# A change to a kernel

A Trainium2 kernel in Tile for eight cores. Each change is traced through the code before it is run; then its result is given, and at the end why.

## The inputs

From the reference program:

~~~python
kernel_name = 'mk_adaln_ffn_d1_seqx_r8_534d3f'
~~~

The reference program's inputs, by name, type and shape, before any split over the cores:

~~~text
x: bfloat16 [128, 32, 512]
cond_512: bfloat16 [128, 64]
L0_cond_weights: bfloat16 [4, 32, 32, 3]
L0_cond_biases: bfloat16 [4, 32]
L0_cond_mod_w: bfloat16 [4, 32, 64]
L0_cond_mod_b: bfloat16 [4, 32]
L0_ffn_gate_w: bfloat16 [16, 512]
L0_ffn_bias: bfloat16 [16]
L0_ffn_Wg: bfloat16 [16, 256, 512]
L0_ffn_Wu: bfloat16 [16, 256, 512]
L0_ffn_Wd: bfloat16 [16, 512, 256]
L0_ffn_Sg: bfloat16 [256, 512]
L0_ffn_Su: bfloat16 [256, 512]
L0_ffn_Sd: bfloat16 [512, 256]
~~~

## The kernel

This version passes the check below.

~~~python
from concourse import mybir
import concourse.bass as bass
from concourse.libnrt import PhysicalAddress, get_dma_mask_from_physical, logical_to_physical_core_id
A3 = ("core_a", "core_b", "hbm")
BF = mybir.dt.bfloat16
F32 = mybir.dt.float32
FR = mybir.dt.float32r
U32 = mybir.dt.uint32
AF = mybir.ActivationFunctionType
OP = mybir.AluOpType
AX = mybir.AxisListType
F16 = mybir.dt.float16
U16 = mybir.dt.uint16
I32 = mybir.dt.int32
PW = [1920, 1536, 1536, 1536]
def input_shard_spec():
    return {
        "x": (A3, None, None),
        "cond_512": (A3, None),
        "L0_ffn_Wg": (("core_a", "core_b"), "hbm", None),
        "L0_ffn_Wu": (("core_a", "core_b"), "hbm", None),
        "L0_ffn_Wd": (("core_a", "core_b"), "hbm", None),
        "L0_ffn_Sg": ("hbm", ("core_a", "core_b")),
        "L0_ffn_Su": ("hbm", ("core_a", "core_b")),
        "L0_ffn_Sd": (A3, None),
    }
def kernel(tc, ins, outs):
    nc = tc.nc
    PS = bass.MemoryType.PSUM
    S = 1.0 / float((32 * 9) ** 0.5)
    groups = [list(range(8))]
    with tc.tile_pool(name="w", bufs=1) as wp, \
         tc.tile_pool(name="dram", bufs=1, space=bass.MemoryType.DRAM) as dp, \
         tc.tile_pool(name="psA", bufs=4, space=PS) as psA:
        every = [wp.tile([128, 8, w], BF, name=f"every{i}") for i, w in enumerate(PW)]
        ident = wp.tile([128, 128], F32, name="ident")
        identb = wp.tile([128, 128], BF, name="identb")
        hTx = wp.tile([128, 2048], BF, name="hTx")
        xbt = wp.tile([128, 2048], BF, name="xbt")
        zb = [wp.tile([128, 1026], BF, name=f"zb{k}") for k in range(3)]
        hT = hTx[:].rearrange("p (t k) -> p t k", k=4)
        xb = xbt[:].rearrange("p (g l) -> p g l", g=4)
        idx1 = [wp.tile([128, 4, 32], U16, name=f"idx1{q}") for q in range(4)]
        idx2 = wp.tile([128, 16, 33], U16, name="idx2")
        cwd = dp.tile([16, 512], BF, name="cwd")
        cwT = wp.tile([16, 512], BF, name="cwT")
        ext = wp.tile([1, 2, 16], I32, name="ext")
        wdS = wp.tile([128, 8, 64], BF, name="wdS")
        ms = tc.manual_schedule(engines={mybir.EngineType.PE, mybir.EngineType.DVE, mybir.EngineType.Activation, mybir.EngineType.Pool})
        ms.__enter__()
        nc.vector.memset(ident[:], 1.0)
        nc.gpsimd.affine_select(out=ident[:], in_=ident[:], pattern=[[-1, 128]], base=0,
                                channel_multiplier=1, compare_op=OP.is_equal, fill=0.0)
        nc.vector.tensor_copy(identb[:], ident[:])
        pe = nc.tensor
        def cols(ap, n, o):
            return ap.shape_from_register(pe.shape_register(n % 4 * 2 + o)) if n else ap
        def width(ap, n, o):
            return ap.shape_from_register(pe.shape_register(8 + n % 12 * 2 + o)) if n else ap
        def wd(n, a):
            if n == 0:
                return every[0][:, :, 1792:1856] if a == 0 else wdS[:]
            i, j = divmod(n - 1, 4)
            return every[i][:, 2 * j:2 * j + 2, 1024 + a * 256:1280 + a * 256]
        def wgu(n, m, a, kt):
            if n == 0:
                return every[0][:, kt * 2 + a, 1536 + m * 128:1664 + m * 128]
            i, j = divmod(n - 1, 4)
            lo = m * 512 + kt * 128
            return every[i][:, 2 * j + a, lo:lo + 128]
        ring = []
        rk = [0]
        sk = [0]
        szt = []
        def nxt():
            rk[0] += 1
            return ring[rk[0] % 4]
        def gate_up(n, pool, x, between=None):
            res = []
            for a in range(2):
                pgu = []
                for m in range(2):
                    p = nxt()
                    for kt in range(4):
                        nc.tensor.matmul(cols(p[:], n, 0), wgu(n, m, a, kt), cols(x[:, :, kt], n, 1), start=(kt == 0), stop=(kt == 3))
                    pgu.append(p)
                if n:
                    sk[0] += 1
                    sg = pool.tile([128, 512], BF, name="sg", tag=("comp", "wsq", "mwT")[sk[0] % 3])
                else:
                    sg = szt[0][:, a]
                nc.scalar.activation(sg if n == 0 else sg[:], pgu[0][:], AF.Silu)
                res.append((sg, pgu[1]))
                if between and a == 0:
                    between()
            return res
        nc.vector.memset(hTx[:, 0:512], 0.0)
        hot = hTx[:, 0:512]
        for k in range(3):
            nc.gpsimd.memset(zb[k][:, 0:2], 0.0)
        with tc.tile_pool(name="c", bufs=1) as cp, \
             tc.tile_pool(name="psB", bufs=2, space=PS) as psB, \
             tc.tile_pool(name="psC", bufs=2, space=PS) as psC:
            pk = [0]
            def ps(dt=F32, shape=(128, 512)):
                pk[0] += 1
                if pk[0] % 3 == 0:
                    return psB.tile(list(shape), dt, name="pb", tag="b")
                return psA.tile(list(shape), dt, name="pa", tag="a")
            mwn = cp.tile([128, 64], BF, name="mwn")
            condn = cp.tile([16, 64], BF, name="condn")
            mbn = cp.tile([8, 4, 32], BF, name="mbn")
            wn = cp.tile([128, 4, 96], BF, name="wn")
            gwn = cp.tile([16, 512], BF, name="gwn")
            gbb = cp.tile([128, 16], BF, name="gbb")
            rawS = cp.tile([128, 2, 128], BF, name="rawS")
            rawSd = cp.tile([64, 256], BF, name="rawSd")
            raw = [cp.tile([128, 2, 512], BF, name=f"raw{e}", tag=f"raw{e}") for e in range(4)]
            rawd = [cp.tile([128, 2, 256], BF, name=f"rawd{e}", tag=f"rawd{e}") for e in range(4)]
            def wload(e, q):
                for m, nm in enumerate("gu"):
                    q.dma_start(out=raw[e][:, m, :], in_=ins["L0_ffn_W" + nm][e, :, :])
                q.dma_start(out=rawd[e][:], in_=ins["L0_ffn_Wd"][e, :, :].rearrange("(q p) i -> p q i", q=2))
            xv = ins["x"][:, :, :].rearrange("(g b) c l -> (b c) g l", g=4)
            nc.sync.dma_start(out=mwn[:], in_=ins["L0_cond_mod_w"][:, :, :].rearrange("l c k -> (l c) k"))
            nc.scalar.dma_start(out=condn[:], in_=ins["cond_512"][:, :])
            for q in range(4):
                (nc.sync, nc.scalar)[q % 2].dma_start(out=wn[32 * q:32 * q + 32, :, :],
                                                      in_=ins["L0_cond_weights"][:, :, :, :].rearrange("l o c k -> o l (c k)"))
            nc.gpsimd.dma_start(out=mbn[0:4, :, :], in_=ins["L0_cond_mod_b"][:, :].unsqueeze(1).to_broadcast([4, 4, 32]))
            nc.gpsimd.dma_start(out=mbn[4:8, :, :], in_=ins["L0_cond_biases"][:, :].unsqueeze(1).to_broadcast([4, 4, 32]))
            wload(0, nc.sync)
            nc.gpsimd.dma_start(out=rawS[:, 0, :], in_=ins["L0_ffn_Sg"][:, :])
            nc.gpsimd.dma_start(out=rawS[:, 1, :], in_=ins["L0_ffn_Su"][:, :])
            nc.gpsimd.dma_start(out=rawSd[:], in_=ins["L0_ffn_Sd"][:, :])
            for h in range(2):
                nc.sync.dma_start(out=xb[:, 2 * h:2 * h + 2], in_=xv[:, 2 * h:2 * h + 2])
            for e in range(1, 4):
                wload(e, nc.sync)
            nc.sync.dma_start(out=gwn[:], in_=ins["L0_ffn_gate_w"][:, :])
            nc.sync.dma_start(out=gbb[:], in_=ins["L0_ffn_bias"][:].unsqueeze(0).to_broadcast([128, 16]))
            warm = cp.tile([1, 1], F32, name="warm")
            nc.vector.memset(warm[:], 1.0)
            nc.scalar.sqrt(warm[:], warm[:])
            mine = [cp.tile([128, w], BF, name=f"mine{i}", tag=f"mine{i % 3}") for i, w in enumerate(PW)]
            def transposes(i):
                def one(blocks, lo, n, k):
                    pt = ps(BF, [128, 8, 128])
                    for j, src in enumerate(blocks):
                        nc.tensor.transpose(pt[:, j, :n], src, identb[0:n, 0:n])
                    dst = mine[i][:, lo:lo + len(blocks) * n].rearrange("p (j n) -> p j n", n=n)
                    if k:
                        nc.scalar.copy(dst, pt[:, :len(blocks), :n])
                    else:
                        nc.vector.tensor_copy(dst, pt[:, :len(blocks), :n])
                one([raw[i][:, m, k * 128:k * 128 + 128] for m in range(2) for k in range(4)], 0, 128, 1)
                one([rawd[i][:, q, a * 128:a * 128 + 128] for a in range(2) for q in range(2)], 1024, 128, 0)
                if i == 0:
                    one([rawS[:, m, :] for m in range(2)], 1536, 128, 0)
                    one([rawSd[:, a * 128:a * 128 + 128] for a in range(2)], 1792, 64, 0)
            def heat(n):
                p = ps()
                for _ in range(n):
                    nc.tensor.matmul(p[:], identb[:], hot, start=True, stop=True)
            heat(6)
            mask4 = cp.tile([128, 4], F32, name="mask4")
            nc.vector.tensor_reduce(out=mask4[:], in_=ident[:].rearrange("p (b c) -> p b c", b=4), axis=AX.X, op=OP.add)
            wv = wn[:].rearrange("p l (c k) -> p l k c", k=3)
            wsq = cp.tile([128, 4, 32, 3], F32, name="wsq", tag="wsq")
            ssq = cp.tile([128, 4, 32], F32, name="ssq")
            comp = cp.tile([128, 2, 6, 32], F32, name="comp", tag="comp")
            nc.gpsimd.memset(comp[:], 0.0)
            NB = cp.tile([128, 16, 128], F32, name="NB", tag="NB")
            W2 = cp.tile([128, 6, 128], FR, name="W2", tag="W2")
            def spread(dst, src, eng):
                for b in range(4):
                    o = dst[:, :, b * 32:b * 32 + 32]
                    if eng is nc.scalar:
                        nc.scalar.activation(o, src, AF.Copy, scale=mask4[:, b:b + 1])
                    else:
                        eng.tensor_scalar(out=o, in0=src, scalar1=mask4[:, b:b + 1], scalar2=None, op0=OP.mult)
            def composite(j, l, f):
                for kk, bl in enumerate((0.125, 0.375, 0.375, 0.125)):
                    sl = comp[:, j, kk:kk + 3, :]
                    nc.vector.scalar_tensor_tensor(out=sl, in0=wv[:, l], scalar=bl * f, in1=sl, op0=OP.mult, op1=OP.add)
            W1 = cp.tile([128, 4, 128], FR, name="W1", tag="W1")[:, 0:3]
            W4 = cp.tile([128, 6, 128], FR, name="W4", tag="W4")
            WQ = cp.tile([128, 4, 128], F32, name="WQ", tag="WQ")
            def flip(dst, j0, n, eng):
                pw = ps(F32, [128, 4, 128])
                for j in range(n):
                    nc.tensor.transpose(pw[:, j, :], NB[:, j0 + j, :], ident[:])
                if eng is nc.scalar:
                    nc.scalar.copy(dst, pw[:, 0:n, :])
                else:
                    nc.vector.tensor_copy(dst, pw[:, 0:n, :])
            pm = psC.tile([128, 512], F32, name="pm")
            pmb = pm[:].bitcast(BF)
            mwT = cp.tile([64, 4, 4, 32], BF, name="mwT", tag="mwT")
            condT = cp.tile([64, 16], BF, name="condT")
            mbT = cp.tile([128, 8], F32, name="mbT")
            nc.tensor.transpose(pmb[0:64, 0:128], mwn[:], identb[:])
            nc.tensor.transpose(pmb[0:64, 128:144], condn[:], identb[0:16, 0:16])
            nc.scalar.copy(mwT[:], pmb[0:64, 0:128].rearrange("k (l c) -> k l c", l=4).unsqueeze(2).to_broadcast([64, 4, 4, 32]))
            nc.vector.tensor_copy(condT[:], pmb[0:64, 128:144])
            def conv(taps):
                p = ps()
                for j, (w, r) in enumerate(taps):
                    nc.tensor.matmul(p[:], w, r, start=(j == 0), stop=(j == len(taps) - 1))
                return p
            spread(NB[:, 0:3], wv[:, 0], nc.vector)
            pst = psC.tile([128, 4, 4, 4], F32, name="pst", tag="pm")
            for l in range(4):
                nc.tensor.matmul(pst[:, l].rearrange("p g b -> p (g b)"), mwT[:, l].rearrange("k r c -> k (r c)"), condT[:], start=True, stop=True)
            nc.tensor.transpose(pmb[:, 256:264], mbn[:].rearrange("p a c -> p (a c)"), identb[0:8, 0:8])
            nc.vector.tensor_copy(mbT[:], pmb[:, 256:264])
            nc.scalar.activation(wsq[:].rearrange("p l c k -> p (l c k)"), wn[:].rearrange("p l f -> p (l f)"), AF.Square)
            stm = cp.tile([128, 4, 4, 4], F32, name="stm")
            st = cp.tile([128, 4, 4], F32, name="st")
            nc.vector.tensor_tensor(out=stm[:].rearrange("p l g b -> p (l g) b"), in0=pst[:].rearrange("p l g b -> p (l g) b"),
                                    in1=mask4[:].unsqueeze(1).to_broadcast([128, 16, 4]), op=OP.mult)
            nc.vector.tensor_reduce(out=st[:], in_=stm[:], axis=AX.X, op=OP.add)
            nc.vector.tensor_tensor(out=st[:], in0=st[:], in1=mbT[:, 0:4].unsqueeze(2).to_broadcast([128, 4, 4]), op=OP.add)
            G = range(4)
            B01 = [cp.tile([128, 2, 514], FR, name=f"B01{g}", tag=f"Ba{g}") for g in G]
            B2 = [cp.tile([128, 2, 514], FR, name=f"B2{g}", tag=f"B2{g}") for g in G]
            for t in B01 + B2:
                nc.gpsimd.memset(t[:, :, 0:514:513].bitcast(F32), 0.0)
            def scale_in(g):
                if g % 2:
                    nc.scalar.activation(B01[g][:, 0, 1:513], xb[:, g], AF.Identity, scale=st[:, 0, g:g + 1])
                else:
                    nc.vector.tensor_scalar(out=B01[g][:, 0, 1:513], in0=xb[:, g], scalar1=st[:, 0, g:g + 1], scalar2=None, op0=OP.mult)
            st2 = cp.tile([128, 4, 4], F32, name="st2")
            nc.vector.tensor_tensor(out=st2[:], in0=st[:], in1=st[:], op=OP.mult)
            flip(W1, 0, 3, nc.scalar)
            scale_in(0)
            scale_in(1)
            nc.vector.tensor_reduce(out=ssq[:], in_=wsq[:], axis=AX.X, op=OP.add)
            spread(NB[:, 3:7], ssq[:], nc.vector)
            spread(NB[:, 7:10], wv[:, 2], nc.gpsimd)
            transposes(0)
            flip(WQ[:], 3, 4, nc.scalar)
            heat(2)
            scale_in(2)
            scale_in(3)
            composite(0, 1, 2.0)
            pd = psC.tile([128, 4, 4], F32, name="pd", tag="pm")
            p1 = [conv([(W1[:, k, :], B01[g][:, 0, k:k + 512]) for k in range(3)]) for g in range(2)]
            for l in range(4):
                nc.tensor.matmul(pd[:, l, :], WQ[:, l, :], st2[:, l, :], start=True, stop=True)
            p1 += [conv([(W1[:, k, :], B01[g][:, 0, k:k + 512]) for k in range(3)]) for g in range(2, 4)]
            D = cp.tile([128, 4, 4], F32, name="D")
            nc.vector.tensor_scalar(out=D[:], in0=pd[:], scalar1=1e-8 / (S * S), scalar2=None, op0=OP.add)
            nc.scalar.sqrt(D[:], D[:])
            nc.vector.reciprocal(D[:], D[:])
            sc = cp.tile([128, 3, 4], F32, name="sc")
            bi = cp.tile([128, 3, 4], F32, name="bi")
            ed = cp.tile([128, 4], F32, name="ed")
            def tt(o, a, b, op=OP.mult):
                nc.vector.tensor_tensor(out=o, in0=a, in1=b, op=op)
            tt(sc[:, 0], D[:, 0], D[:, 1])
            tt(sc[:, 1], st[:, 1], st[:, 2])
            tt(sc[:, 2], D[:, 2], st[:, 3])
            nc.vector.tensor_scalar(out=bi[:, 0], in0=D[:, 1], scalar1=mbT[:, 4:5], scalar2=None, op0=OP.mult)
            nc.vector.tensor_scalar(out=bi[:, 1], in0=st[:, 2], scalar1=mbT[:, 5:6], scalar2=2.0, op0=OP.mult, op1=OP.mult)
            nc.vector.tensor_scalar(out=bi[:, 2], in0=st[:, 3], scalar1=mbT[:, 6:7], scalar2=None, op0=OP.mult)
            nc.vector.tensor_scalar(out=ed[:], in0=bi[:, 1], scalar1=-0.125, scalar2=None, op0=OP.mult)
            for b in range(4):
                nc.scalar.activation(W2[:, :, b * 32:b * 32 + 32], comp[:, 0], AF.Copy, scale=mask4[:, b:b + 1])
            cctx = tc.collective(replica_groups=groups, shared_outs=[e[:] for e in every], sems=4)
            cc = cctx.__enter__()
            def gather(i):
                if i:
                    transposes(i)
                cc.remote_dma_broadcast_einops(every[i][:], mine[i][:], remote_sem=cc.sems[i], repeat="R p f -> S p R f")
            gather(0)
            cnt = [0]
            def evac(out, p, scale, bias):
                cnt[0] += 1
                if cnt[0] % 2:
                    nc.scalar.activation(out, p, AF.Identity, bias=bias, scale=scale)
                else:
                    nc.vector.tensor_scalar(out=out, in0=p, scalar1=scale, scalar2=bias, op0=OP.mult, op1=OP.add)
            for g in G:
                evac(B01[g][:, 1, 1:513], p1[g][:], sc[:, 0, g:g + 1], bi[:, 0, g:g + 1])
            W3 = cp.tile([128, 3, 128], FR, name="W3", tag="W1")
            flip(W3[:], 7, 3, nc.scalar)
            composite(1, 3, 1.0)
            spread(NB[:, 10:16], comp[:, 1], nc.gpsimd)
            gather(1)
            nc.scalar.activation(warm[:], D[0:1, 0, 0:1], AF.Sigmoid)
            for g in G:
                b1 = B01[g][:, 1]
                for q in range(2):
                    p = conv([(W2[:, q, :], b1[:, 2:514]), (W2[:, 2 + q, :], b1[:, 1:513]), (W2[:, 4 + q, :], b1[:, 0:512])])
                    evac(B2[g][:, q, 1:513], p[:], sc[:, 1, g:g + 1], bi[:, 1, g:g + 1])
                bf = B2[g][:].rearrange("p a c -> p (a c)")[:, 1:1028:1025]
                nc.vector.tensor_scalar(out=bf, in0=bf.bitcast(F32), scalar1=ed[:, g:g + 1], scalar2=None, op0=OP.add)
            flip(W4[:, 0:3], 10, 3, nc.scalar)
            flip(W4[:, 3:6], 13, 3, nc.vector)
            gather(2)
            B3 = [cp.tile([128, 2, 514], FR, name=f"B3{g}", tag=f"Ba{g}") for g in G]
            for t in B3:
                nc.gpsimd.memset(t[:, :, 0:514:513].bitcast(F32), 0.0)
            for g in G:
                b2 = B2[g]
                p = conv([(W3[:, 1, :], b2[:, 0, 1:513]), (W3[:, 0, :], b2[:, 1, 0:512]), (W3[:, 2, :], b2[:, 1, 1:513])])
                evac(B3[g][:, 0, 1:513], p[:], sc[:, 2, g:g + 1], bi[:, 2, g:g + 1])
                p = conv([(W3[:, 0, :], b2[:, 0, 1:513]), (W3[:, 1, :], b2[:, 1, 1:513]), (W3[:, 2, :], b2[:, 0, 2:514])])
                evac(B3[g][:, 1, 1:513], p[:], sc[:, 2, g:g + 1], bi[:, 2, g:g + 1])
            gather(3)
            for i in range(4):
                cc.wait_inc(cc.sems[i], 16, acquire=[every[i][:]])
            cctx.__exit__(None, None, None)
            gwT = cp.tile([128, 4, 16], FR, name="gwT")
            pg = psC.tile([128, 512], F32, name="pg", tag="pm")
            pgb = pg[:].bitcast(BF)
            for kt in range(4):
                nc.tensor.transpose(pgb[:, kt * 16:kt * 16 + 16], gwn[:, kt * 128:kt * 128 + 128], identb[0:16, 0:16])
            nc.vector.tensor_copy(gwT[:].rearrange("p a b -> p (a b)"), pgb[:, 0:64])
            sig = cp.tile([128, 4, 16], F32, name="sig")
            score = cp.tile([128, 4, 20], F32, name="score")
            rest = cp.tile([128, 4, 20], F32, name="rest")
            picked = cp.tile([128, 4, 16], F32, name="picked")
            used = cp.tile([128, 4, 16], BF, name="used")
            cw = cp.tile([128, 4, 16], BF, name="cw")
            top = cp.tile([128, 4, 8], F32, name="top")
            nc.gpsimd.memset(score[:, :, 16:20], -1e30)
            nc.gpsimd.memset(idx2[:, :, 32:33], 0)
            tri = cp.tile([128, 128], BF, name="tri")
            nc.gpsimd.memset(tri[:], 1.0)
            nc.gpsimd.affine_select(out=tri[:], in_=tri[:], pattern=[[1, 128]], base=0, channel_multiplier=-1,
                                    compare_op=OP.is_gt, fill=0.0)
            io32 = cp.tile([128, 32], F16, name="io32")
            nc.gpsimd.iota(io32[:], pattern=[[1, 32]], base=0, channel_multiplier=0, allow_small_or_imprecise_dtypes=True)
            tval = cp.tile([128, 4], F32, name="tval")
            nc.gpsimd.iota(tval[:], pattern=[[256, 4]], base=0, channel_multiplier=2, allow_small_or_imprecise_dtypes=True)
            lane = cp.tile([128, 128], I32, name="lane", tag="wsq")
            nc.gpsimd.iota(lane[:], pattern=[[1, 128]], base=128, channel_multiplier=-1)
            R = cp.tile([128, 128], F16, name="R")
            m8 = cp.tile([128, 8], F32, name="m8")
            nc.gpsimd.memset(m8[:], 1.0)
            nc.gpsimd.affine_select(out=m8[:], in_=m8[:], pattern=[[-16, 8]], base=0, channel_multiplier=1,
                                    compare_op=OP.is_ge, fill=0.0)
            nc.gpsimd.affine_select(out=m8[:], in_=m8[:], pattern=[[16, 8]], base=15, channel_multiplier=-1,
                                    compare_op=OP.is_ge, fill=0.0)
            nc.vector.tensor_scalar(out=lane[:], in0=lane[:], scalar1=15, scalar2=None, op0=OP.bitwise_and)
            nc.vector.tensor_scalar(out=R[:], in0=lane[:], scalar1=0.0, scalar2=None, op0=OP.is_equal)
            nc.vector.tensor_copy(wdS[:], every[0][:, :, 1856:1920])
            ones = cp.tile([128, 128], BF, name="ones")
            nc.gpsimd.memset(ones[:], 1.0)
            hh = cp.tile([128, 4, 512], F32, name="hh", tag="NB")
            pl = psC.tile([128, 4, 16], F32, name="pl", tag="pm")
            def last_conv(g):
                p = conv([(W4[:, t, :], B3[g][:, t % 2, t // 2:t // 2 + 512]) for t in range(6)])
                evac(hh[:, g], p[:], D[:, 3, g:g + 1], mbT[:, 7:8])
            def to_tokens(g):
                pT = ps(F32, [128, 4, 128])
                for kt in range(4):
                    nc.tensor.transpose(pT[:, kt, :], hh[:, g, kt * 128:kt * 128 + 128], ident[:])
                hTr = cp.tile([128, 4, 128], FR, name="hTr", tag=f"raw{g}")
                nc.scalar.copy(hTr[:], pT[:])
                nc.vector.tensor_copy(hT[:, g * 128:g * 128 + 128, :].rearrange("p t k -> p k t"), pT[:])
                return hTr
            def logits(g, hTr):
                for kt in range(4):
                    nc.tensor.matmul(pl[:, g], hTr[:, kt, :], gwT[:, kt, :], start=(kt == 0), stop=(kt == 3))
            last_conv(0)
            last_conv(1)
            last_conv(2)
            hr = [to_tokens(0)]
            last_conv(3)
            hr.append(to_tokens(1))
            hr.append(to_tokens(2))
            logits(0, hr[0])
            logits(1, hr[1])
            hr.append(to_tokens(3))
            logits(2, hr[2])
            logits(3, hr[3])
            nc.scalar.activation(sig[:], pl[:], AF.Sigmoid)
            ring.extend(psA.tile([128, 512], F32, name=f"ring{k}", tag="a") for k in range(4))
            def combine_weights():
                tt(score[:, :, 0:16], sig[:], gbb[:].unsqueeze(1).to_broadcast([128, 4, 16]), OP.add)
                for g in G:
                    nc.vector.max(out=top[:, g, :], in_=score[:, g, 0:16])
                nc.vector.memset(top[:, :, 4:8], -1e30)
                den = cp.tile([128, 4], F32, name="den")
                nc.vector.tensor_reduce(out=den[:], in_=top[:, :, 0:4], axis=AX.X, op=OP.add)
                for g in G:
                    nc.vector.match_replace(out=rest[:, g], in_to_replace=top[:, g, :], in_values=score[:, g], imm_value=0.0)
                nc.vector.tensor_scalar(out=den[:], in0=den[:], scalar1=1e-20, scalar2=None, op0=OP.add)
                nc.vector.reciprocal(den[:], den[:])
                tt(picked[:], score[:, :, 0:16], rest[:, :, 0:16], OP.subtract)
                tt(cw[:], picked[:], den[:].unsqueeze(2).to_broadcast([128, 4, 16]))
                nc.vector.tensor_scalar(out=used[:], in0=picked[:], scalar1=0.0, scalar2=None, op0=OP.not_equal)
                pos = psC.tile([128, 4, 16], F32, name="pos", tag="pm")
                for g in G:
                    for q in range(g + 1):
                        nc.tensor.matmul(pos[:, g], tri[:] if q == g else ones[:], used[:, q], start=(q == 0), stop=(q == g))
                pcw = psC.tile([128, 1024], BF, name="pcw", tag="pm")
                for g in G:
                    nc.tensor.transpose(pcw[0:16, g * 128:g * 128 + 128], cw[:, g, :], identb[:])
                pn = psB.tile([128, 16], F32, name="pn", tag="b")
                for g in G:
                    nc.tensor.matmul(pn[0:1, :], ones[:, 0:1], used[:, g], start=(g == 0), stop=(g == 3))
                return pos, pcw, pn
            def heat_b(n):
                p = psB.tile([128, 512], F32, name="hb", tag="b")
                for _ in range(n):
                    nc.tensor.matmul(p[:], identb[:], hot, start=True, stop=True)
            chain = []
            szt.append(cp.tile([128, 4, 512], BF, name="szt", tag="NB"))
            gs = gate_up(0, wp, hT, lambda: chain.extend(combine_weights()))
            pos, pcw, pn = chain
            slot1 = cp.tile([128, 4, 16], F32, name="slot1")
            nc.vector.scalar_tensor_tensor(out=slot1[:], in0=pos[:], scalar=1.0, in1=used[:], op0=OP.add, op1=OP.mult)
            si = cp.tile([128, 64], I32, name="si")
            nc.vector.tensor_scalar(out=si[:], in0=slot1[:].rearrange("p g e -> p (g e)"), scalar1=-1.0, scalar2=None, op0=OP.add)
            sd = cp.tile([128, 64], I32, name="sd")
            sm = cp.tile([128, 64], I32, name="sm")
            nc.vector.tensor_scalar(out=sm[:], in0=si[:], scalar1=15, scalar2=None, op0=OP.bitwise_and)
            nc.vector.tensor_scalar(out=sd[:], in0=si[:], scalar1=4, scalar2=None, op0=OP.arith_shift_right)
            sdh = cp.tile([128, 16, 4], F16, name="sdh")
            smh = cp.tile([128, 16, 4], F16, name="smh")
            nc.vector.tensor_copy(smh[:].rearrange("p a i -> p (a i)"), sm[:])
            nc.vector.tensor_copy(sdh[:].rearrange("p a i -> p (a i)"), sd[:])
            nc.vector.tensor_copy(cwT[:], pcw[0:16, 0:512])
            nc.sync.dma_start(out=cwd[:], in_=cwT[:])
            tok16 = cp.tile([16, 512], F16, name="tok16", tag="rawd0")
            VE = cp.tile([128, 16, 4, 8], F16, name="VE", tag="rawd1")
            def lists(q):
                Bm = cp.tile([128, 16, 16], F16, name="Bm", tag=f"rawd{q % 2 + 2}")
                Bt = cp.tile([128, 16, 16], F16, name="Bt", tag=f"raw{q % 2 + 2}")
                A = cp.tile([128, 16, 32], F16, name="A", tag=f"raw{q % 2}")
                tt(Bm[:], smh[:, :, q:q + 1].to_broadcast([128, 16, 16]), io32[:, 0:16].unsqueeze(1).to_broadcast([128, 16, 16]), OP.is_equal)
                for g in G:
                    nc.scalar.activation(Bt[:, g * 4:g * 4 + 4].rearrange("p j c -> p (j c)"),
                                         Bm[:, g * 4:g * 4 + 4].rearrange("p j c -> p (j c)"), AF.Copy, scale=tval[:, g:g + 1])
                tt(A[:], sdh[:, :, q:q + 1].to_broadcast([128, 16, 32]), io32[:].unsqueeze(1).to_broadcast([128, 16, 32]), OP.is_equal)
                pi = psC.tile([128, 128], F32, name="pi", tag="pm")
                for k in range(4):
                    for g in G:
                        nc.tensor.matmul(pi[0:16, k * 32:k * 32 + 32], Bt[:, g * 4 + k], A[:, g * 4 + k], start=(g == 0), stop=(g == 3))
                nc.scalar.copy(tok16[:, q * 128:q * 128 + 128], pi[0:16, :])
                pr = psC.tile([128, 128], F32, name="pr", tag="pm")
                nc.tensor.matmul(pr[:], R[0:16, :], tok16[:, q * 128:q * 128 + 128], start=True, stop=True)
                nc.scalar.copy(idx1[q][:].rearrange("p e c -> p (e c)"), pr[:])
            heat_b(4)
            lists(0)
            lists(1)
            nc.vector.tensor_scalar(out=ext[:, 0], in0=pn[0:1, :], scalar1=1.0, scalar2=None, op0=OP.max)
            nact = cp.tile([1, 16], F32, name="nact")
            nc.vector.tensor_scalar(out=nact[:], in0=pn[0:1, :], scalar1=1.0, scalar2=255.0, op0=OP.min, op1=OP.mult)
            nc.vector.tensor_scalar(out=ext[:, 1], in0=nact[:], scalar1=1.0, scalar2=None, op0=OP.add)
            for g in G:
                tt(VE[:, :, g], slot1[:, g].unsqueeze(2).to_broadcast([128, 16, 8]), m8[:].unsqueeze(1).to_broadcast([128, 16, 8]))
            pv = psC.tile([128, 512], F32, name="pv", tag="pm")
            nc.tensor.matmul(pv[:], R[:], VE[:].rearrange("p e g c -> p (e g c)"), start=True, stop=True)
            nc.scalar.copy(idx2[:, :, 0:32], pv[:].rearrange("p (e c) -> p e c", e=16))
            lists(2)
            lists(3)
            z_s = [szt[0][:, 2 + a] for a in range(2)]
            for a in range(2):
                tt(z_s[a], gs[a][1][:], gs[a][0])
            ms.__exit__(None, None, None)
            every_o = every[0][:].rearrange("p r c -> p (r c)")[:, 0:14336].rearrange("p (g r c) -> p g r c", g=4, r=7)
            acc = [psB.tile([128, 512], F32, name=f"acc{g}", tag="b") for g in range(2)]
            acc += [psC.tile([128, 512], F32, name=f"acc{g}", tag="pm") for g in range(2, 4)]
            cwr = []
            for i in range(4):
                cwr.append(cp.tile([128, 2048], BF, name=f"cwr{i}", tag=f"B2{i}"))
                (nc.sync, nc.scalar)[i % 2].dma_start(out=cwr[i][:].rearrange("p (j t) -> p j t", j=4),
                                                      in_=cwd[i::4, :].unsqueeze(0).to_broadcast([128, 4, 512]))
            NU = 17
            LAST = 9
            def eid(n):
                return (n - 1) // 4 + (n - 1) % 4 * 4
            def extents(n):
                e = eid(n)
                c = pe.value_load(ext[0:1, 0, e:e + 1], min_val=1, max_val=512)
                v = pe.value_load(ext[0:1, 1, e:e + 1], min_val=1, max_val=256)
                pe.move_shape([pe.shape_register(n % 4 * 2), pe.shape_register(n % 4 * 2 + 1)], [[(1, c)], [(4, c)]])
                pe.move_shape([pe.shape_register(8 + n % 12 * 2), pe.shape_register(9 + n % 12 * 2)],
                              [[(1, v), (256, 2)], [(1, v), (PW[(n - 1) // 4], 2)]])
            def down(n, z, gs, aa=(0, 1)):
                for g in gs:
                    for a in aa:
                        nc.tensor.matmul(width(acc[g][:], n, 0), z[a][:, g * 128:g * 128 + 128], width(wd(n, a), n, 1),
                                         start=(n == 0 and a == 0), stop=(n == 0 and a == 1))
            def gather_in(n):
                x = cp.tile([128, 512, 4], BF, name="x", tag=f"Ba{n % 4}")
                nc.gpsimd.indirect_copy(x[:].rearrange("p t k -> p (t k)").bitcast(U32).rearrange("p (t k) -> p t k", k=2),
                                        hTx[:].bitcast(U32).rearrange("p (t k) -> p t k", k=2),
                                        idx1[(n - 1) // 4][:, (n - 1) % 4], i_know_this_is_slow=True)
                return x
            def spread_out(n):
                zt = cp.tile([128, 1032], BF, name="zt", tag=("W2", "W4")[n % 2])
                nc.gpsimd.indirect_copy(zt[:].bitcast(U32), zb[n % 3][:].bitcast(U32), idx2[:, eid(n)],
                                        i_know_this_is_slow=True)
                return zt
            ztag = ["mine0", "mine1", "mine2", "W1", "WQ", "raw0", "raw1", "raw2", "raw3"]
            def weigh(n, zt):
                zz = cp.tile([128, 2, 512], BF, name="zz", tag=ztag[n % 9])
                z = [zz[:, 0], zz[:, 1]]
                for a in range(2):
                    nc.vector.tensor_tensor(out=z[a], in0=zt[:].rearrange("p (t a) -> p t a", a=2)[:, 0:512, a],
                                            in1=cwr[(n - 1) // 4][:, (n - 1) % 4 * 512:(n - 1) % 4 * 512 + 512], op=OP.mult)
                return z
            zs = {0: z_s}
            xs = {}
            ms = tc.manual_schedule(engines={mybir.EngineType.PE, mybir.EngineType.DVE, mybir.EngineType.Pool})
            ms.__enter__()
            for n in range(1, 4):
                xs[n] = gather_in(n)
            down(0, zs[0], range(4), (0,))
            for n in range(1, NU):
                extents(n)
                res = gate_up(n, cp, xs.pop(n))
                zv = zb[n % 3][:].rearrange("p (t a) -> p t a", a=2)
                for a in range(2):
                    nc.vector.tensor_tensor(out=zv[:, 1:513, a], in0=res[a][1][:], in1=res[a][0][:], op=OP.mult)
                zt = spread_out(n)
                if n + 3 < NU:
                    xs[n + 3] = gather_in(n + 3)
                if n > 1:
                    zs[n - 1] = weigh(n - 1, prev)
                prev = zt
                if 2 < n <= LAST:
                    down(n - 2, zs.pop(n - 2), range(4))
            zs[NU - 1] = weigh(NU - 1, prev)
            mo = [cp.tile([128, 512], BF, name=f"mo{g}", tag=f"rawd{g}") for g in range(4)]
            for g in range(4):
                for n in sorted(zs)[1:]:
                    down(n, zs[n], [g])
                down(0, zs[0], [g], (1,))
                nc.vector.tensor_tensor(out=mo[g][:], in0=acc[g][:], in1=xb[:, g], op=OP.add)
            ms.__exit__(None, None, None)
            ov = outs[0][:, :, :].rearrange("(r g b) c l -> g (b c) r l", r=8, g=4)
            def route(arm, r):
                base = arm.logical - arm.logical % 8
                dst = logical_to_physical_core_id(base, arm.node_id_4)
                return PhysicalAddress.from_phys(dst), get_dma_mask_from_physical(
                    logical_to_physical_core_id(base + r, arm.node_id_4), dst)
            with tc.collective(replica_groups=groups, shared_outs=[every[0][:]], sems=4) as cc:
                for g in range(4):
                    for arm in tc.SwitchCoreId([mybir.EngineType.Pool, mybir.EngineType.SP]):
                        r = arm.logical % 8
                        if r:
                            pa, mask = route(arm, r)
                            cc.remote_dma(every_o[:, g, r - 1], mo[g][:], remote_sem=cc.sems[g], pid=pa.pnc,
                                          routing_id=pa.rid, dma_engine_mask=mask)
                        else:
                            n = sum(bin(route(arm, q)[1]).count("1") for q in range(1, 8))
                            if g == 0:
                                cc.wait_entry_barrier(synchronizes=[every[0][:]])
                            cc.wait_inc(cc.sems[g], n, acquire=[every_o[:, g]])
                            nc.sync.dma_start(out=ov[g][:, 0], in_=mo[g][:])
                            nc.sync.dma_start(out=ov[g][:, 1:8], in_=every_o[:, g])
~~~

## The check

Each version is built for the chip and then run in the instruction-level simulator with its race detector on. The run must end, and the outputs must be finite and agree with the reference within bounds. A version can fail by a data race, a semaphore race, a deadlock, NaN or inf, wrong values, a read of memory that it has not written, or a refusal by the build. The simulator fills memory that was never written with NaN and refuses most reads of bytes that still belong to an earlier tile. Tile gives a tile its slot at its first write; tiles of one tag take their slots in the order in which the code first writes them, while other ready work may be reordered; a deadlock over slots is found when the kernel is built.

## Change 1, to the kernel above

~~~diff
--- before.py
+++ after.py
@@ -1,5 +1,6 @@
 from concourse import mybir
 import concourse.bass as bass
+from concourse.dve_ops import TENSOR_TENSOR_REDUCE
 from concourse.libnrt import PhysicalAddress, get_dma_mask_from_physical, logical_to_physical_core_id
 A3 = ("core_a", "core_b", "hbm")
 BF = mybir.dt.bfloat16
@@ -55,6 +56,8 @@
         pe = nc.tensor
         def cols(ap, n, o):
             return ap.shape_from_register(pe.shape_register(n % 4 * 2 + o)) if n else ap
+        def vcols(ap, n, o):
+            return ap.shape_from_register(nc.vector.shape_register(n % 4 * 2 + o))
         def width(ap, n, o):
             return ap.shape_from_register(pe.shape_register(8 + n % 12 * 2 + o)) if n else ap
         def wd(n, a):
@@ -97,7 +100,7 @@
         nc.vector.memset(hTx[:, 0:512], 0.0)
         hot = hTx[:, 0:512]
         for k in range(3):
-            nc.gpsimd.memset(zb[k][:, 0:2], 0.0)
+            nc.gpsimd.memset(zb[k][:].bitcast(F32), 0.0)
         with tc.tile_pool(name="c", bufs=1) as cp, \
              tc.tile_pool(name="psB", bufs=2, space=PS) as psB, \
              tc.tile_pool(name="psC", bufs=2, space=PS) as psC:
@@ -167,7 +170,7 @@
             nc.vector.tensor_reduce(out=mask4[:], in_=ident[:].rearrange("p (b c) -> p b c", b=4), axis=AX.X, op=OP.add)
             wv = wn[:].rearrange("p l (c k) -> p l k c", k=3)
             wsq = cp.tile([128, 4, 32, 3], F32, name="wsq", tag="wsq")
-            ssq = cp.tile([128, 4, 32], F32, name="ssq")
+            ssq = cp.tile([128, 4, 32], F32, name="ssq", tag="ssq")
             comp = cp.tile([128, 2, 6, 32], F32, name="comp", tag="comp")
             nc.gpsimd.memset(comp[:], 0.0)
             NB = cp.tile([128, 16, 128], F32, name="NB", tag="NB")
@@ -404,6 +407,8 @@
                 pn = psB.tile([128, 16], F32, name="pn", tag="b")
                 for g in G:
                     nc.tensor.matmul(pn[0:1, :], ones[:, 0:1], used[:, g], start=(g == 0), stop=(g == 3))
+                nc.scalar.copy(cwT[:], pcw[0:16, 0:512])
+                nc.sync.dma_start(out=cwd[:], in_=cwT[:])
                 return pos, pcw, pn
             def heat_b(n):
                 p = psB.tile([128, 512], F32, name="hb", tag="b")
@@ -425,11 +430,9 @@
             smh = cp.tile([128, 16, 4], F16, name="smh")
             nc.vector.tensor_copy(smh[:].rearrange("p a i -> p (a i)"), sm[:])
             nc.vector.tensor_copy(sdh[:].rearrange("p a i -> p (a i)"), sd[:])
-            nc.vector.tensor_copy(cwT[:], pcw[0:16, 0:512])
-            nc.sync.dma_start(out=cwd[:], in_=cwT[:])
             tok16 = cp.tile([16, 512], F16, name="tok16", tag="rawd0")
             VE = cp.tile([128, 16, 4, 8], F16, name="VE", tag="rawd1")
-            def lists(q):
+            def hots(q):
                 Bm = cp.tile([128, 16, 16], F16, name="Bm", tag=f"rawd{q % 2 + 2}")
                 Bt = cp.tile([128, 16, 16], F16, name="Bt", tag=f"raw{q % 2 + 2}")
                 A = cp.tile([128, 16, 32], F16, name="A", tag=f"raw{q % 2}")
@@ -438,51 +441,52 @@
                     nc.scalar.activation(Bt[:, g * 4:g * 4 + 4].rearrange("p j c -> p (j c)"),
                                          Bm[:, g * 4:g * 4 + 4].rearrange("p j c -> p (j c)"), AF.Copy, scale=tval[:, g:g + 1])
                 tt(A[:], sdh[:, :, q:q + 1].to_broadcast([128, 16, 32]), io32[:].unsqueeze(1).to_broadcast([128, 16, 32]), OP.is_equal)
+                return Bt, A
+            def slots(q, ba):
+                Bt, A = ba
                 pi = psC.tile([128, 128], F32, name="pi", tag="pm")
                 for k in range(4):
                     for g in G:
                         nc.tensor.matmul(pi[0:16, k * 32:k * 32 + 32], Bt[:, g * 4 + k], A[:, g * 4 + k], start=(g == 0), stop=(g == 3))
                 nc.scalar.copy(tok16[:, q * 128:q * 128 + 128], pi[0:16, :])
+            def lanes(q):
                 pr = psC.tile([128, 128], F32, name="pr", tag="pm")
                 nc.tensor.matmul(pr[:], R[0:16, :], tok16[:, q * 128:q * 128 + 128], start=True, stop=True)
                 nc.scalar.copy(idx1[q][:].rearrange("p e c -> p (e c)"), pr[:])
             heat_b(4)
-            lists(0)
-            lists(1)
+            ba = [hots(0), hots(1)]
             nc.vector.tensor_scalar(out=ext[:, 0], in0=pn[0:1, :], scalar1=1.0, scalar2=None, op0=OP.max)
             nact = cp.tile([1, 16], F32, name="nact")
             nc.vector.tensor_scalar(out=nact[:], in0=pn[0:1, :], scalar1=1.0, scalar2=255.0, op0=OP.min, op1=OP.mult)
             nc.vector.tensor_scalar(out=ext[:, 1], in0=nact[:], scalar1=1.0, scalar2=None, op0=OP.add)
-            for g in G:
-                tt(VE[:, :, g], slot1[:, g].unsqueeze(2).to_broadcast([128, 16, 8]), m8[:].unsqueeze(1).to_broadcast([128, 16, 8]))
-            pv = psC.tile([128, 512], F32, name="pv", tag="pm")
-            nc.tensor.matmul(pv[:], R[:], VE[:].rearrange("p e g c -> p (e g c)"), start=True, stop=True)
-            nc.scalar.copy(idx2[:, :, 0:32], pv[:].rearrange("p (e c) -> p e c", e=16))
-            lists(2)
-            lists(3)
             z_s = [szt[0][:, 2 + a] for a in range(2)]
+            slots(0, ba[0])
+            heat_b(2)
+            lanes(0)
             for a in range(2):
                 tt(z_s[a], gs[a][1][:], gs[a][0])
-            ms.__exit__(None, None, None)
-            every_o = every[0][:].rearrange("p r c -> p (r c)")[:, 0:14336].rearrange("p (g r c) -> p g r c", g=4, r=7)
-            acc = [psB.tile([128, 512], F32, name=f"acc{g}", tag="b") for g in range(2)]
-            acc += [psC.tile([128, 512], F32, name=f"acc{g}", tag="pm") for g in range(2, 4)]
+            slots(1, ba[1])
+            lanes(1)
             cwr = []
             for i in range(4):
                 cwr.append(cp.tile([128, 2048], BF, name=f"cwr{i}", tag=f"B2{i}"))
-                (nc.sync, nc.scalar)[i % 2].dma_start(out=cwr[i][:].rearrange("p (j t) -> p j t", j=4),
+                nc.sync.dma_start(out=cwr[i][:].rearrange("p (j t) -> p j t", j=4),
                                                       in_=cwd[i::4, :].unsqueeze(0).to_broadcast([128, 4, 512]))
+            every_o = every[0][:].rearrange("p r c -> p (r c)")[:, 0:14336].rearrange("p (g r c) -> p g r c", g=4, r=7)
             NU = 17
-            LAST = 9
+            LAST = 12
+            AHEAD = 4
             def eid(n):
                 return (n - 1) // 4 + (n - 1) % 4 * 4
             def extents(n):
                 e = eid(n)
                 c = pe.value_load(ext[0:1, 0, e:e + 1], min_val=1, max_val=512)
                 v = pe.value_load(ext[0:1, 1, e:e + 1], min_val=1, max_val=256)
-                pe.move_shape([pe.shape_register(n % 4 * 2), pe.shape_register(n % 4 * 2 + 1)], [[(1, c)], [(4, c)]])
-                pe.move_shape([pe.shape_register(8 + n % 12 * 2), pe.shape_register(9 + n % 12 * 2)],
-                              [[(1, v), (256, 2)], [(1, v), (PW[(n - 1) // 4], 2)]])
+                pe.move_shape([pe.shape_register(k) for k in (n % 4 * 2, n % 4 * 2 + 1, 8 + n % 12 * 2, 9 + n % 12 * 2)],
+                              [[(1, c)], [(4, c)], [(1, v), (256, 2)], [(1, v), (PW[(n - 1) // 4], 2)]])
+                dve = nc.vector
+                c = dve.value_load(ext[0:1, 0, e:e + 1], min_val=1, max_val=512)
+                dve.move_shape([dve.shape_register(n % 4 * 2), dve.shape_register(n % 4 * 2 + 1)], [[(1, c)], [(2, c)]])
             def down(n, z, gs, aa=(0, 1)):
                 for g in gs:
                     for a in aa:
@@ -509,32 +513,51 @@
                 return z
             zs = {0: z_s}
             xs = {}
-            ms = tc.manual_schedule(engines={mybir.EngineType.PE, mybir.EngineType.DVE, mybir.EngineType.Pool})
-            ms.__enter__()
-            for n in range(1, 4):
+            acc = []
+            for n in range(1, 1 + AHEAD):
                 xs[n] = gather_in(n)
-            down(0, zs[0], range(4), (0,))
+            extents(1)
+            for g in G:
+                tt(VE[:, :, g], slot1[:, g].unsqueeze(2).to_broadcast([128, 16, 8]), m8[:].unsqueeze(1).to_broadcast([128, 16, 8]))
+            heat_b(2)
+            pv = psC.tile([128, 512], F32, name="pv", tag="pm")
+            nc.tensor.matmul(pv[:], R[:], VE[:].rearrange("p e g c -> p (e g c)"), start=True, stop=True)
+            nc.scalar.copy(idx2[:, :, 0:32], pv[:].rearrange("p (e c) -> p e c", e=16))
             for n in range(1, NU):
-                extents(n)
                 res = gate_up(n, cp, xs.pop(n))
                 zv = zb[n % 3][:].rearrange("p (t a) -> p t a", a=2)
                 for a in range(2):
-                    nc.vector.tensor_tensor(out=zv[:, 1:513, a], in0=res[a][1][:], in1=res[a][0][:], op=OP.mult)
+                    nc.vector.custom_op(TENSOR_TENSOR_REDUCE, out=vcols(zv[:, 1:513, a], n, 1), in0=vcols(res[a][1][:], n, 0), in1=vcols(res[a][0][:], n, 0), s1=1.0)
                 zt = spread_out(n)
-                if n + 3 < NU:
-                    xs[n + 3] = gather_in(n + 3)
+                if n + AHEAD < NU:
+                    xs[n + AHEAD] = gather_in(n + AHEAD)
+                if n + 1 < NU:
+                    extents(n + 1)
                 if n > 1:
                     zs[n - 1] = weigh(n - 1, prev)
                 prev = zt
+                if n < 3:
+                    b = hots(n + 1)
+                    slots(n + 1, b)
+                    heat_b(1)
+                    lanes(n + 1)
+                if n == 2:
+                    acc += [psB.tile([128, 512], F32, name=f"acc{g}", tag="b") for g in range(2)]
+                    acc += [psC.tile([128, 512], F32, name=f"acc{g}", tag="pm") for g in range(2, 4)]
+                    down(0, zs[0], range(4), (0,))
                 if 2 < n <= LAST:
                     down(n - 2, zs.pop(n - 2), range(4))
             zs[NU - 1] = weigh(NU - 1, prev)
-            mo = [cp.tile([128, 512], BF, name=f"mo{g}", tag=f"rawd{g}") for g in range(4)]
+            parts = [(0, 0, 512), (1, 0, 512), (2, 0, 512), (3, 0, 256), (3, 256, 512)]
+            mo = []
             for g in range(4):
                 for n in sorted(zs)[1:]:
                     down(n, zs[n], [g])
                 down(0, zs[0], [g], (1,))
-                nc.vector.tensor_tensor(out=mo[g][:], in0=acc[g][:], in1=xb[:, g], op=OP.add)
+                for k, (_, lo, hi) in enumerate(parts):
+                    if parts[k][0] == g:
+                        mo.append(cp.tile([128, hi - lo], BF, name=f"mo{k}", tag=f"rawd{k}" if k < 4 else "ssq"))
+                        nc.vector.tensor_tensor(out=mo[k][:], in0=acc[g][:, lo:hi], in1=xb[:, g, lo:hi], op=OP.add)
             ms.__exit__(None, None, None)
             ov = outs[0][:, :, :].rearrange("(r g b) c l -> g (b c) r l", r=8, g=4)
             def route(arm, r):
@@ -542,18 +565,18 @@
                 dst = logical_to_physical_core_id(base, arm.node_id_4)
                 return PhysicalAddress.from_phys(dst), get_dma_mask_from_physical(
                     logical_to_physical_core_id(base + r, arm.node_id_4), dst)
-            with tc.collective(replica_groups=groups, shared_outs=[every[0][:]], sems=4) as cc:
-                for g in range(4):
+            with tc.collective(replica_groups=groups, shared_outs=[every[0][:]], sems=5) as cc:
+                for k, (g, lo, hi) in enumerate(parts):
                     for arm in tc.SwitchCoreId([mybir.EngineType.Pool, mybir.EngineType.SP]):
                         r = arm.logical % 8
                         if r:
                             pa, mask = route(arm, r)
-                            cc.remote_dma(every_o[:, g, r - 1], mo[g][:], remote_sem=cc.sems[g], pid=pa.pnc,
+                            cc.remote_dma(every_o[:, g, r - 1, lo:hi], mo[k][:], remote_sem=cc.sems[k], pid=pa.pnc,
                                           routing_id=pa.rid, dma_engine_mask=mask)
                         else:
                             n = sum(bin(route(arm, q)[1]).count("1") for q in range(1, 8))
-                            if g == 0:
+                            if k == 0:
                                 cc.wait_entry_barrier(synchronizes=[every[0][:]])
-                            cc.wait_inc(cc.sems[g], n, acquire=[every_o[:, g]])
-                            nc.sync.dma_start(out=ov[g][:, 0], in_=mo[g][:])
-                            nc.sync.dma_start(out=ov[g][:, 1:8], in_=every_o[:, g])
+                            cc.wait_inc(cc.sems[k], n, acquire=[every_o[:, g, :, lo:hi]])
+                            nc.sync.dma_start(out=ov[g][:, 0, lo:hi], in_=mo[k][:])
+                            nc.sync.dma_start(out=ov[g][:, 1:8, lo:hi], in_=every_o[:, g, :, lo:hi])
~~~

### Trace

1. The hunks in order.
 a. Import of `TENSOR_TENSOR_REDUCE`; new `vcols`, using DVE shape registers `n % 4 * 2 + o`.
 b. `zb[k]` is zeroed whole as F32 instead of columns 0:2.
 c. `ssq` gets the explicit tag "ssq".
 d. The `cwT` copy moves from DVE to Activation, and with the `cwd` DMA into `combine_weights`.
 e. `lists` is split into `hots`, `slots` and `lanes`; q = 0, 1 run before the loop, 2 and 3 inside it at n = 1, 2. Tags rawd2/3, raw0-3, pm.
 f. The middle `ms.__exit__` and second `ms.__enter__` go; `cwr` DMAs are all on sync; `acc` is made at n = 2.
 g. `LAST` becomes 12, `AHEAD` 4; `extents` makes one PE `move_shape` of four and adds a DVE load and `move_shape`.
 h. `VE`/`pv`/`idx2` move after the first gathers.
 i. The gating multiply becomes `custom_op` with register widths.
 j. The output is sent in five parts with five semaphores; `mo4` takes tag "ssq".

2. Schedule contexts. One exit and one enter are removed, and the last `ms.__exit__` remains, so the contexts balance. Activation now also keeps code order in the loop. All four engines follow one code order, so a cycle needs a tile whose first write precedes, in the code, the last access to the tile it displaces. Steps 3 to 6 look for one.

3. PSUM tag "pm", two slots. The sequence is pg, pl, pos, pcw, pi0, pr0, pi1, pr1, pv, pi2, pr2, pi3, pr3, acc2, acc3.
 pi0 displaces pos, read last by `slot1`, which precedes it. pr0 displaces pcw, whose reader `nc.scalar.copy(cwT[:], pcw[0:16, 0:512])` is now inside `combine_weights`. Each later tile's copy comes before the tile two places on: pv displaces pi1, copied to `tok16`; pi2 displaces pr1, copied to `idx1[1]`; acc2 and acc3 displace pi3 and pr3, copied.
 Tag "b": pn, hb(4), hb(2), hb(2), then hb(1) at n = 1 and n = 2, then acc0, acc1. The first hb(2) displaces pn; both readers of pn, the `ext[:, 0]` and `nact` lines, are earlier. After acc no `heat_b` runs. No cycle, and no two live accumulators share a bank.

4. SBUF tags. `hots(0)` takes rawd2, raw2, raw0; `hots(1)` takes rawd3, raw3, raw1. These displace `hTr`, read last by `logits(3, hr[3])`. `hots(2)` displaces tiles last read by `slots(0, ba[0])`, earlier. Does `hots(3)` at n = 2 meet a `zz` tile in raw0-3? `ztag` index 5 is raw0, first used by `weigh(5)` at n = 6, later.
 `tok16` in rawd0 is used last by `lanes(3)` at n = 2, and VE in rawd1 by `pv`; `mo0` and `mo1` come after the loop. `mo4` is 256 × 2 = 512 bytes; `ssq` is 4 × 32 × 4 = 512 bytes, last read by `spread(NB[:, 3:7], ssq[:], nc.vector)`. The fit is exact.

5. Gathers four ahead. The initial x1..x4 take Ba1, Ba2, Ba3, Ba0, displacing B3, read last by `last_conv`. At n = 1, `gather_in(5)` takes Ba1 after `gate_up(1)` read x1. At n = 12, `gather_in(16)` takes Ba0 after `gate_up(12)`; at n = 13 the guard 17 < 17 is false.
 Are the indices ready? x1..x4 need `idx1[0]`, written by `lanes(0)`; x5 needs `idx1[1]` from `lanes(1)`, before the loop; x9 at n = 5 needs `idx1[2]`, written at n = 1; x13 at n = 9 needs `idx1[3]`, written at n = 2. `spread_out(1)` needs `idx2`, whose columns 0:32 are copied before the loop and column 32 was cleared long before.

6. Delayed downs. At n = 3..12 units 1..10 are accumulated; units 11..16 remain. `sorted(zs)[1:]` skips unit 0, whose second half follows with `stop`. Unit 0's first half at n = 2 starts every acc bank before `down(1)` at n = 3.
 PE width slots: `extents(13)` at n = 12 rewrites slot 1, last used by unit 1 at n = 3; `extents(16)` rewrites slot 4, unit 4 having finished at n = 6. `zz` slots: `weigh(10)` at n = 11 reuses mine1 of unit 1; `weigh(16)` at the end reuses unit 7's slot, finished at n = 9. Six live units fit nine tags.
 Column slots: `extents(n + 1)` rewrites slot (n+1) % 4, used last by unit n−3. `extents(1)` comes before the loop, so unit 1 has its registers.

7. DVE registers. `ext` is written by DVE before `extents(1)`, and `dve.value_load` reads it; Tile tracks engine and sequencer separately and places the wait. Patterns are `(1, c)` for PSUM and `sg`, and `(2, c)` for `zv[:, 1:513, a]`, whose element step is 2. They match. The four-register PE call mixes 1-D and 2-D patterns; the two-register calls already used each kind. Whether the builder caps the list is not printed.

8. The custom op. Output is bf16 in SBUF; in0 is F32 in PSUM, in1 bf16 in SBUF: one PSUM tensor, which the Trainium skill's PSUM page allows for VectorE. Only one SBUF input exists, so the quadrant hazard does not arise.
 The op's body is not printed: with `s1=1.0` as the scale the product equals the old multiply; no accumulator output is given. The Trainium skill's page on write accounting demands an exact element count; out and both inputs all carry c elements. Whether the op accepts a missing accumulator is left out of the code.

9. Are zb's unwritten columns harmful? Only positions 1..c are written. `spread_out` picks by `idx2`, which carries `slot1`: 0 for an unused token, 1..count for a used one, and c = max(count, 1). Index 0 reads the zero pair. For unit 1 the positions above c hold zeros from `nc.gpsimd.memset(zb[k][:].bitcast(F32), 0.0)`: 1026 bf16 are 513 whole F32, so even the declared 513-pair source is written. For n = 4 they hold older finite products, never selected. Values agree.
 Silu still covers 512 columns of `pgu[0]`; ring banks were fully written by unit 0, so stale columns are finite.

10. Reuse around the multiply. `zb[n % 3]` at n is last read by `spread_out(n - 3)`. `sg` rotates over three tags: at n = 2, a = 1, it displaces n = 1, a = 0, consumed by the n = 1 custom op. `zt` at n displaces n−2, weighed in iteration n−1. The z_s multiplies still read ring tiles before `gate_up(1)` writes them.

11. Weights. `cwT` is written by Activation, sent to `cwd`, and `cwr` reads `cwd`; these are tile accesses, so completion waits are generated though all are on sync. `cwr` is 4096 bytes in B2's 4112. `weigh(1)` at n = 2 waits on it.

12. Output. Parts 3 and 4 split g = 3 at column 256. `mo` is appended in order 0, 1, 2, 3, 4. Each part has its own semaphore: the receiver waits n on `cc.sems[k]`, fed by seven senders with the same masks as summed. Remote writes for k = 3 and k = 4 name disjoint columns, and each out DMA reads only `lo:hi`. The entry wait stays at k == 0. Together the parts cover all 512 columns. Nothing open.

13. Weighing. No slot cycle, unordered access or unwritten read was found. The riskiest new access is the short write to `zb` through register shapes, closed by the full memset and by slots never exceeding c. What stays open is the builder's acceptance of the custom op with register shapes and of the four-entry `move_shape`. The forecast is a pass, with a refusal by the build as the main alternative.

Verdict before the run: it passes the check (chance of passing: 76 in 100).

### Result

The version passed the check.

## Why change 1 passed

A near version read memory that it had not written, or went out of bounds:

~~~text
concourse.bass_interp.WorkerFailure: Worker process crashed during simulation: 1 (exit code 1), 2 (exit code 1), 3 (exit code 1), 4 (exit code 1), 5 (exit code 1), 6 (exit code 1), 7 (exit code 1), 8 (exit code 1)
Worker 1 raised RuntimeError: Attempt to read data for sbuf tensor zb1_111 (id: 15) accessed memory that's partially uninitialized
(The other workers' errors are in this exception's `raised`, and on stderr.)
~~~

From that version to this one (the hunks that bear on the fault; 7 others are left out):

~~~diff
--- before.py
+++ after.py
@@ -101,5 +101,5 @@
         hot = hTx[:, 0:512]
         for k in range(3):
-            nc.gpsimd.memset(zb[k][:, 0:2], 0.0)
+            nc.gpsimd.memset(zb[k][:].bitcast(F32), 0.0)
         with tc.tile_pool(name="c", bufs=1) as cp, \
              tc.tile_pool(name="psB", bufs=2, space=PS) as psB, \
~~~

The easiest place to break was the gating multiply. Its output is now `vcols(zv[:, 1:513, a], n, 1)`, so DVE writes only the c positions that `extents` loaded, where the old `tensor_tensor` wrote all 512. `spread_out` still declares the whole of `zb[n % 3][:].bitcast(U32)` as its source.

The near version cleared only `zb[k][:, 0:2]`. Its run stopped with `sbuf tensor zb1_111` "partially uninitialized". `zb1` is first filled by unit 1, and the pairs above its c had no writer. The message does not name the reader; it is likely the `indirect_copy` of `spread_out(1)`. The rule comes from the message and the check: a read like this one may not cover bytes never written.

Here `nc.gpsimd.memset(zb[k][:].bitcast(F32), 0.0)` writes 1026 bf16, that is 513 F32 words, the whole tile, before any unit. Later units leave older finite products above their c. These are not selected: `idx2` carries `slot1`, which is 0 or at most the unit's count, and index 0 reads the cleared first pair.

In the kernel before the change the short memset was enough, because the multiply wrote positions 1 to 512 in full. The other lines of change 1, such as the later `idx2` and the five-part output, do not supply the bytes the message names.

The trace in hindsight. The forecast was right. Step 9 decided it: it asked who writes the columns above c, and closed on the full memset and on `idx2` never selecting them.

One step has false words. Step 4 says the tiles `hots(2)` displaces are "last read by `slots(0, ba[0])`". That holds for `Bt` and `A` in raw2 and raw0; `Bm` in rawd2 is read last by the Activation copies inside `hots(0)`. Both are earlier, so the conclusion stands. The same step says that the tiles of `hots(0)` and `hots(1)` displace `hTr`. That holds for raw0 to raw3; rawd2 and rawd3 held the `rawd` loads, read last by `transposes(2)` and `transposes(3)`, which are earlier too.

Steps 7, 8 and 13 left to the builder the four-entry `move_shape`, the custom op without an accumulator output, and its register shapes. The pass settles that the build accepts them and that the values agree in the simulator. It says nothing of the chip, which was not run.

To carry over. When a full-width write is narrowed to a run-time count, check that every later read declared over the full tile still finds bytes written once, even where its indices do not select them.
